# A change to a kernel

A Trainium2 kernel in raw Bass. Each change is traced through the code before it is run; then its result is given, and at the end why.

## The inputs

The reference program's inputs, by name, type and shape:

~~~text
L0_attn_h: float32 [2, 1024, 256]
L0_attn_Wq_c: float32 [256, 64]
L0_attn_Wq_up: float32 [64, 2048]
L0_attn_Wk: float32 [256, 128]
L0_attn_Wv: float32 [256, 128]
L0_attn_W_comp: float32 [4096, 128]
L0_attn_q_norm_w: float32 [128]
L0_attn_k_norm_w: float32 [128]
L0_attn_sink: float32 [16]
L0_attn_Wg: float32 [4, 512, 256]
L0_attn_Wo: float32 [1024, 256]
L0_ffn_weight: float32 [256, 256]
L0_ffn_bias: float32 [256]
~~~

## The kernel

This version passes the check below. Parts that the changes do not touch are left out, as marked.

~~~python
from contextlib import ExitStack
import concourse.bass as bass
import numpy as np
from concourse import mybir
BATCH, SEQ, HID = 2, 1024, 256
HEADS, D, QC = 16, 128, 64
BLK, WIN = 16, 64
ROPE = 64
GROUPS, INTER = 4, 256
CAP = 50.0
P = 128
NT = BATCH * SEQ // P
EARLY = 12
SPREAD = 2.0 ** 3.5
TPB = SEQ // P
NBLK = SEQ // BLK
PAIRS = HEADS // 2
KC = HID // P
VW = D + 1
SPAN = WIN + SEQ
SCALE = float(D) ** -0.5
TAB = 2 * ROPE
MASKED = -1e30
SUB = 8
CHUNKS = BATCH * TPB
# ... lines 26 to 39 left out
def build(nc, h, wqc, wqup, wk, wv, wcomp, qnw, knw, sink, wg, wo, fw, fb, rope_t, block_t, window_t, out):
    f32, bf16, i32 = mybir.dt.float32, mybir.dt.bfloat16, mybir.dt.int32
    f32r, f16 = mybir.dt.float32r, mybir.dt.float16
    ALU, ACT, AX = mybir.AluOpType, mybir.ActivationFunctionType, mybir.AxisListType
# ... lines 44 to 46 left out
    with ctx:
# ... lines 48 to 52 left out
        def sem(name):
            return ctx.enter_context(nc.semaphore(name))
        H = sb("H", [P, NT, HID])
        ident = sb("ident", [P, P])
        rope_s = sb("rope_s", [P, TPB, TAB])
# ... lines 58 to 60 left out
        wqup_p = sb("wqup_p", [P, 2, HEADS * D], f32r)
        xcT = sb("xcT", [P, NT * P], f32r)
        kT = sb("kT", [P, 2, BATCH * SPAN], f16)
        V = sb("V", [P, 2 * NT, VW])
# ... lines 65 to 68 left out
        CW = sb("CW", [P, CHUNKS, HID])
        wqc2 = over("wqc2", [P, 2, KC, 2, QC], f32r)
        wfT = sb("wfT", [P, KC, HID])
        fb_s = sb("fb_s", [P, HID])
        sinkb = sb("sinkb", [P, HEADS])
        e0, e1w, skp, skm = (sb(n, [P, HEADS]) for n in ("e0", "e1w", "skp", "skm"))
        e1 = sb("e1", [P, PAIRS])
        qw, kw, wqk = (sb(n, [P, 1]) for n in ("qw", "kw", "wqk"))
# ... lines 77 to 91 left out
        K = room_K[:, :].rearrange("p (t d) -> p t d", d=D)
# ... lines 93 to 95 left out
        sq = part(room_wg, 0, "p (a d) -> p a d", d=D)
        sqk = part(room_wgT, 0, "p (a d) -> p a d", d=D)
        rt1 = part(room_comp, 2048, "p (a d) -> p a d", HEADS * ROPE, d=ROPE)
        rt2 = part(room_comp, 3072, "p (a d) -> p a d", HEADS * ROPE, d=ROPE)
        wqup_s, rest = (CW[:, TPB * n:TPB * (n + 1), :].rearrange("p a n -> p (a n)") for n in range(2))
        fw_s = part(rest, 0, "p (k n) -> p k n", KC * HID, k=KC)
        wkv_s = part(rest, 512, "p (k n) -> p k n", KC * 2 * D, k=KC)
        wqc_s = part(rest, 1024, "p (k n) -> p k n", KC * QC, k=KC)
        ones = rest[:, 1280:1408]
        tables, window = rest[:, 1408:1408 + P + NBLK], rest[:, 1600:1664]
        fw_a, fw_b = (part(room_comp, 512 * n, "p (k n) -> p k n", KC * HID, k=KC) for n in range(2))
        E = part(room_comp, 0, "p (c a q) -> p c a q", c=2, q=WIN)
        Pm = part(room_wg, 0, "p (c a q) -> p c a q", c=2, q=WIN)
        ao = part(room_wg, 2048, "p (c a d) -> p c a d", c=2, d=D)
        qp = part(room_K, 0, "p (h a d) -> p h a d", h=2, d=D // 2).bitcast(f16)
        qT = part(room_h, 0, "p (h a q) -> p h a q", h=2, q=P // 2).bitcast(f16)
        Ec = part(room_h, 3072, "p (n a) -> p n a", HEADS * NBLK, a=HEADS)
        x1T = part(room_h, 2048, "p (k n) -> p k n", KC * P, k=KC)
# ... lines 114 to 116 left out
        PcT = part(room_wo, 1024, "p (a q) -> p a q", TPB * P, q=P)
        ssk = sb("ssk", [P, NT + 1])
# ... lines 119 to 123 left out
        nx, ny, nu, nt = (sb(n, [P, NT + 2]) for n in ("nx", "ny", "nu", "nt"))
        PS = ctx.enter_context(nc.psum_tensor("PS", [P, 8 * 512], f32))
        def bank(b, n=1):
            return PS[:, 512 * b:512 * (b + n)]
        s_h = [sem(f"s_h{g}") for g in range(4)]
        s_tab, s_blk, s_comp, s_wg, s_wo, s_wk, s_wqc, s_wq, s_small = (sem(n) for n in (
            "s_tab", "s_blk", "s_comp", "s_wg", "s_wo", "s_wk", "s_wqc", "s_wq", "s_small"))
        s_id = sem("s_id")
        s_ps = sem("s_ps")
        s_eva, s_evd = sem("s_eva"), sem("s_evd")
# ... lines 134 to 139 stand in the diff
        s_sm, s_e, s_keep = sem("s_sm"), sem("s_e"), sem("s_keep")
        s_cwa, s_cwd, s_cww, s_cwr = sem("s_cwa"), sem("s_cwd"), sem("s_cww"), sem("s_cwr")
        s_setp, s_sets, s_setd = sem("s_setp"), sem("s_sets"), sem("s_setd")
        p_q, p_sw, p_cs, p_o, p_qt, p_pv, p_ct, p_at, p_xt, p_f = (sem(n) for n in (
            "p_q", "p_sw", "p_cs", "p_o", "p_qt", "p_pv", "p_ct", "p_at", "p_xt", "p_f"))
        a_sq, a_tanh, a_es, a_ec, a_qt, a_ct, a_at, a_xt = (sem(n) for n in (
            "a_sq", "a_tanh", "a_es", "a_ec", "a_qt", "a_ct", "a_at", "a_xt"))
        d_nq, d_nl, g_rs = sem("d_nq"), sem("d_nl"), sem("g_rs")
        d_red, d_qn, d_rope, d_add, d_cmax, d_rc, d_ql, d_ao, d_al, d_fr, d_y = (sem(n) for n in (
            "d_red", "d_qn", "d_rope", "d_add", "d_cmax", "d_rc", "d_ql", "d_ao", "d_al", "d_fr", "d_y"))
        g_mask, g_cn, g_rl, g_x1, g_xb, g_out = (sem(n) for n in ("g_mask", "g_cn", "g_rl", "g_x1", "g_xb", "g_out"))
        s_out, s_qt = sem("s_out"), sem("s_qt")
        s_chain = sem("s_chain")
        def qbank(hf):
            return bank(2 * hf, 2)
        def ffn_bank(mid):
            return bank(7) if mid else bank(6)
        def wait(eng, s, value):
            if value > 0:
                eng.wait_ge(s, value)
        def groups(t):
            return t % TPB + 1
# ... lines 162 to 176 stand in the diff
            return qbank(hf).rearrange("p (a d) -> p a d", d=D)
        def key_parts(g):
            if g == 4:
# ... lines 180 to 199 stand in the diff
            for g in ours(mine, G_CW, 8):
                eng.wait_ge(s_ps, G_CW + g + 1)
                copy(staged[:, 2 * g:2 * g + 2, :], two(G_CW + g)).then_inc(s_cwd if mine else s_cwa, 1)
# ... lines 203 to 212 stand in the diff
            if G_WE <= g < G_CW:
                eng.wait_ge(s_wl, g - G_WE + 1)
                return
            if G_CW <= g < G_FT:
# ... lines 217 to 223 stand in the diff
            for i in range(-1, NT + 2):
                body(i, *(0 <= i + 1 - n < NT for n in range(4)))
        block_ctx = ctx.enter_context(nc.Block())
        @block_ctx.sync
# ... lines 228 to 241 stand in the diff
                    heads = slice(8 * hf, 8 * hf + 8)
                    sp.wait_ge(ready, 2 * t + hf + 1)
                    sp.dma_start(qT[:, n, heads, :], qp[:, n, heads, :].rearrange("p a d -> p (a d)"),
                                 transpose=True).then_inc(s_qt, 16)
            for i in range(-1, NT + 2):
                if i == 0:
                    sp.wait_ge(s_cwa, 5)
                    sp.wait_ge(s_cwd, 3)
                    sp.dma_start(cw_rows, staged.rearrange("p h c -> p (h c)")).then_inc(s_cww, 16)
                if i + 1 < NT:
                    queries(i + 1)
                if i == 0:
                    sp.wait_ge(s_cww, 16)
                    sp.dma_start(CW[:, :, :], cw_rows.rearrange("(g i) (h c) -> (i h) g c", i=SUB, h=HEADS)).then_inc(s_cwr, 16)
                if i >= 2:
                    sp.wait_ge(g_out, i - 1)
                    sp.dma_start(out_v[(i - 2) * P:(i - 1) * P, :], res[:, :]).then_inc(s_out, 16)
            sp.wait_ge(s_out, 16 * NT + 16)
        @block_ctx.tensor
        def _(pe):
# ... lines 262 to 285 stand in the diff
                        for n, (hp, wp) in enumerate(PARTS):
# ... lines 287 to 294 stand in the diff
                                            start=m == k == 0, stop=m == BLK - 1 and k == KC - 1)
            end(last)
            pe.wait_ge(s_wr, 2)
            for g in range(4):
                b = begin(G_XC + g)
                at = (g % 2) * 512
                for k in range(KC):
                    for n, (hp, wp) in enumerate(PARTS):
                        last = nc.tensor.matmul(b, wqc2[:, wp, k, :, :].rearrange("p r n -> p (r n)"),
# ... lines 304 to 309 stand in the diff
                for k in range(KC):
                    for f in range(2):
                        last = nc.tensor.transpose(b[:, (2 * k + f) * P:(2 * k + f + 1) * P],
                                                   wg_s[:, 2 * g + f, k * P:(k + 1) * P], ident[:, :])
                end(last)
            pe.wait_ge(s_kn, 1)
            for g in range(4):
                b = begin(G_KT + g)
                for t in range(4):
                    last = nc.tensor.transpose(b[:, t * P:(t + 1) * P], K[:, 4 * g + t, :], ident[:, :])
                end(last)
            b = begin(G_CKT)
            end(nc.tensor.transpose(b[:, 0:P], K[:, NT, :], ident[:, :]))
# ... lines 323 to 336 stand in the diff
                        for k in range(KC):
                            last = nc.tensor.matmul(b[:, f * HID:(f + 1) * HID], wgT[:, k, hd * P:(hd + 1) * P],
                                                    wo_s[:, (hd // GROUPS) * KC + k, :], start=k == 0, stop=k == KC - 1)
                    end(last)
            def ffn_weights():
                pe.wait_ge(s_fw, 1)
                b = begin(G_FT)
                for k in range(KC):
                    for o in range(KC):
                        last = nc.tensor.transpose(b[:, (2 * k + o) * P:(2 * k + o + 1) * P],
                                                   wfT[:, o, k * P:(k + 1) * P], ident[:, :])
                end(last)
            def value_weights():
# ... lines 350 to 356 stand in the diff
                            last = nc.tensor.matmul(b[:, f * HID:(f + 1) * HID], ckTv[:, kp, :], Weff[:, wp, 2 * g + f, :],
                                                    start=n == 0, stop=n == 2)
                    end(last)
# ... lines 360 to 374 stand in the diff
                    for k in range(KC):
                        last = nc.tensor.transpose(ffn_bank(mid)[:, HID + k * P:HID + (k + 1) * P],
                                                   x1[:, k * P:(k + 1) * P], ident[:, :])
                    last.then_inc(p_xt, 1)
                def feed_forward():
                    pe.wait_ge(a_xt, i - 1)
                    for k in range(KC):
                        last = nc.tensor.matmul(ffn_bank(mid)[:, HID:2 * HID], x1T[:, k, :], wfT[:, k, :],
                                                start=k == 0, stop=k == KC - 1)
                    last.then_inc(p_f, 1)
# ... lines 385 to 391 stand in the diff
                    pe.wait_ge(s_setd, 2)
                if mid:
                    pe.wait_ge(s_qt, 64 * i + 64)
                    at = i * P + (i // TPB) * WIN
                    for u, b in enumerate((6, 4, 5, 6)):
                        wait(pe, *((d_ao, 2 * i), (d_al, 2 * i), (d_al, 2 * i), (a_tanh, 4 * i + 1))[u])
                        c, hf = divmod(u, 2)
                        for n, (kp, qp) in enumerate(PARTS):
                            last = nc.tensor.matmul(bank(b), kT[:, kp, at + c * WIN:at + c * WIN + P],
# ... lines 401 to 405 left out
                    first, n = (i // TPB) * NBLK, SUB * groups(i)
                    for hf in range(2):
                        pe.wait_ge(a_tanh, 4 * i + 2 + hf)
                        nc.tensor.matmul(bank(4 + hf)[:, 0:8 * n], level[:, :], below[:, 8 * hf:8 * hf + 8, NBLK - n:],
                                         start=True, stop=True)
                        for hd in range(8):
                            for kp, qp in PARTS:
                                last = nc.tensor.matmul(bank(4 + hf)[:, hd * n:hd * n + n - 1],
                                                        qT[:, qp, 8 * hf + hd, :], ckTs[:, kp, first:first + n - 1],
# ... lines 415 to 420 left out
                o = bank(7)[:, 0:HID]
                def project_blocks(start, chunks):
                    if 0 in chunks:
                        pe.wait_ge(a_ct, t + 1)
# ... lines 425 to 427 left out
                    for g in chunks:
                        rows = P - HEADS if g == end else P
                        last = nc.tensor.matmul(o, PcT[0:rows, g, :], CW[0:rows, TPB * (t // TPB) + g, :],
                                                start=start and g == 0, stop=not start and g == end)
                    return last
                if proj:
# ... lines 434 to 436 left out
                    wait(pe, d_y, t)
# ... lines 438 to 442 left out
                    pe.wait_ge(d_al, 2 * t + 2)
# ... lines 444 to 454 left out
                def values(c):
                    pe.wait_ge(g_mask, 2 * i + c + 1)
                    if c == 0:
                        pe.wait_ge(a_tanh, 4 * i + 4)
                    else:
                        pe.wait_ge(d_ao, 2 * i + 1)
                    for pr in (3, 4, 5, 0, 1, 2, 6, 7):
                        if c == 0 and pr in (0, 6):
                            pe.wait_ge(a_ec, 2 * i + 1 + pr // 6)
                        pv = bank((4, 6, 5)[pr // 3])[:, (pr % 3) * VW:(pr % 3 + 1) * VW]
                        last = nc.tensor.matmul(pv, Pm[:, c, 2 * pr:2 * pr + 2, :], V[:, 2 * i + c, :],
                                                start=True, stop=True)
                    last.then_inc(p_pv, 1)
                if mid:
                    values(0)
# ... lines 470 to 474 left out
                if mid:
                    values(1)
                def probs_T(n):
                    chunks = range(4 * n, min(4 * n + 4, groups(i)))
                    for g in chunks:
                        last = nc.tensor.transpose(bank(n)[:, (g % 4) * P:(g % 4 + 1) * P],
                                                   Ec[:, SUB * g:SUB * (g + 1), :], ident[:, :])
                    if groups(i) - 1 in chunks:
                        last.then_inc(p_ct, 1)
                def output_T(c):
                    pe.wait_ge(d_ao, 2 * i + c + 1)
                    for pr in range(PAIRS):
                        last = nc.tensor.transpose(bank((2, 4)[c], 2)[:, pr * P:(pr + 1) * P], ao[:, c, pr, :], ident[:, :])
# ... lines 488 to 494 left out
                    if front:
                        pe.wait_ge(d_ql, 2 * i + 4)
                    output_T(0)
                    output_T(1)
            all_steps(step)
        @block_ctx.scalar
        def _(act):
# ... lines 502 to 512 stand in the diff
                act.wait_ge(s_ps, g + 1)
                nc.scalar.mul(dst, src, scale).then_inc(s_eva, 1)
            act.wait_ge(s_wk, 32)
# ... lines 516 to 531 stand in the diff
            for g in range(4):
                act.wait_ge(s_ps, G_XC + g + 1)
                nc.scalar.activation(xcT[0:QC, g * 512:(g + 1) * 512], gbank(G_XC + g)[0:QC, :],
                                     ACT.Copy).then_inc(s_hi, 1)
            act.wait_ge(s_blk, 16)
# ... lines 537 to 543 stand in the diff
            nc.scalar.activation(e0[:, :], skm[:, :], ACT.Exp, scale=-1.0).then_inc(s_e, 1)
            nc.scalar.activation(e1w[:, :], skp[:, :], ACT.Exp).then_inc(s_e, 1)
            for g in range(5):
                act.wait_ge(s_ps, G_KT + g + 1)
                if g == 4:
                    act.wait_ge(s_setd, 1)
                nc.scalar.mul(*key_parts(g)[:2], wqk[:, 0:1]).then_inc(s_hi, 1)
            if by_scalar[G_FS]:
                evac(G_FS, fscale[:, :], gbank(G_FS)[:, 0:1], 1.0 / (HID * HID))
            def output_weights():
                for g in range(8):
                    act.wait_ge(s_ps, G_WE + g + 1)
                    nc.scalar.activation(Weff[:, 0, 2 * g:2 * g + 2, :], two(G_WE + g), ACT.Copy).then_inc(s_wh, 1)
            def step(i, front, mid, proj, ffn):
# ... lines 558 to 563 stand in the diff
                                             qbank(hf).rearrange("p (a d) -> p a d", d=D),
                                             ACT.Square).then_inc(a_sq, 1)
                if ffn:
                    act.wait_ge(p_xt, i - 1)
                    narrow(x1T[:, :, :], ffn_bank(mid)[:, HID:2 * HID].rearrange("p (k n) -> p k n", k=KC), a_xt)
                if i == -1:
                    output_weights()
                if mid:
                    for u, b in enumerate((6, 4, 5, 6)):
                        c, hf = divmod(u, 2)
                        if hf == 0:
                            wait(act, g_mask, 2 * i + c - 1)
                        act.wait_ge(p_sw, 4 * i + u + 1)
                        nc.scalar.activation(E[:, c, 8 * hf:8 * hf + 8, :], bank(b).rearrange("p (a q) -> p a q", q=WIN),
# ... lines 578 to 581 left out
                if mid:
                    if i == 0:
                        evac(G_FT, wfT[:, :, :], two(G_FT))
                    act.wait_ge(d_cmax, i + 1)
                    wait(act, p_ct, i)
                    n = SUB * groups(i)
                    for hd in range(HEADS):
                        last = nc.scalar.activation(Ec[:, 0:n, hd], bank(4 + hd // 8)[:, (hd % 8) * n:(hd % 8 + 1) * n], ACT.Exp,
                                                    bias=mn[:, hd:hd + 1], accum_out=sc[:, hd:hd + 1])
                        if hd % 8 == 7:
                            last.then_inc(a_ec, 1)
# ... lines 593 to 598 stand in the diff
                    value_weights(act, nc.scalar.copy, 0)
                if mid:
                    def output_T(c):
                        act.wait_ge(p_at, 2 * i + c + 1)
                        narrow(aoT[:, 0, :, :, c, :], bank((2, 4)[c], 2).rearrange("p (a r q) -> p a r q", r=2, q=WIN), a_at)
                    act.wait_ge(p_ct, i + 1)
                    n = groups(i)
                    narrow(PcT[:, 0:n, :], bank(0, 2)[:, 0:n * P].rearrange("p (a q) -> p a q", q=P), a_ct)
# ... lines 607 to 612 left out
        def _(dve):
            V_ = nc.vector
            since = [0]
            def link(ins):
                ins.then_inc(s_chain, 1)
                since[0] += 1
                dve.wait_ge(s_chain, since[0])
# ... lines 620 to 624 left out
            def rsqrt_part(n, x, yv, uv, tv):
# ... lines 626 to 628 left out
                elif n == 1:
                    chained(V_.tensor_scalar(yv.bitcast(i32), uv.bitcast(i32), -1.0, float(0x5F3759DF), ALU.mult, ALU.add))
                elif n in (2, 5):
                    chained(V_.tensor_tensor(uv, x, yv, ALU.mult))
                elif n == 3:
                    chained(V_.scalar_tensor_tensor(uv, uv, -0.5, yv, ALU.mult, ALU.mult))
                elif n == 4:
                    chained(V_.scalar_tensor_tensor(yv, uv, 1.5, yv, ALU.add, ALU.mult))
                elif n == 6:
                    chained(V_.tensor_tensor(uv, uv, yv, ALU.mult))
                elif n == 7:
                    chained(V_.tensor_scalar(tv, uv, 0.375, -1.25, ALU.mult, ALU.add))
                elif n == 8:
                    chained(V_.tensor_tensor(uv, uv, tv, ALU.mult))
                else:
                    chained(V_.scalar_tensor_tensor(yv, uv, 1.875, yv, ALU.add, ALU.mult))
# ... lines 645 to 648 left out
            def evac(g, dst, src, scale=None):
                dve.wait_ge(s_ps, g + 1)
                if scale is None:
                    V_.tensor_copy(dst, src).then_inc(s_evd, 1)
                else:
                    V_.tensor_scalar(dst, src, scale, None, ALU.mult).then_inc(s_evd, 1)
            V_.memset(ones[:, :], 1.0).then_inc(s_id, 1)
            windows = V[:, :, :].rearrange("p (b w) d -> p b w d", b=BATCH)
            V_.memset(windows[0:64, :, 1:, D], 1.0)
            V_.memset(windows[64:P, :, :, D], 1.0)
            V_.memset(windows[0:64, :, 0, :], 0.0)
            dve.wait_ge(s_wp, 1)
            V_.tensor_tensor(wkv[:, 1, :, :], wkv_s[:, :, :], wkv[:, 0, :, :].bitcast(f32), ALU.subtract).then_inc(s_wr, 1)
# ... lines 662 to 684 stand in the diff
            dve.wait_ge(s_tab, 32)
            for bt in range(BATCH):
# ... lines 687 to 696 stand in the diff
            V_.tensor_reduce(fsum[:, :], fw_s[:, :, :], AX.XY, ALU.add, apply_absolute_value=True).then_inc(s_fs, 1)
            link(V_.scalar_tensor_tensor(wqk[:, :], qw[:, :], SPREAD ** -0.5, kw[:, :], ALU.mult, ALU.mult))
            link(V_.tensor_scalar(skm[:, :], sinkb[:, :], 0.0, None, ALU.max))
            V_.tensor_tensor(skp[:, :], sinkb[:, :], skm[:, :], ALU.subtract).then_inc(s_sm, 1)
            for g in range(4):
                dve.wait_ge(s_hi, 6 + g)
                hi, src, lo = key_parts(g)
                V_.scalar_tensor_tensor(lo, src, wqk[:, 0:1], hi, ALU.mult, ALU.subtract).then_inc(s_lo, 1)
            dve.wait_ge(s_ps, G_CKT + 1)
            hi, src, lo = key_parts(4)
            link(V_.tensor_scalar(ckTv[:, 0, :], src, kw[:, 0:1], None, ALU.mult))
            V_.scalar_tensor_tensor(ckTv[:, 1, :], src, kw[:, 0:1], ckTv[:, 0, :].bitcast(f32), ALU.mult,
                                    ALU.subtract).then_inc(s_setd, 1)
            dve.wait_ge(s_hi, 10)
            V_.scalar_tensor_tensor(lo, src, wqk[:, 0:1], hi, ALU.mult, ALU.subtract).then_inc(s_lo, 1)
            if not by_scalar[G_FS]:
                evac(G_FS, fscale[:, :], gbank(G_FS)[:, 0:1], 1.0 / (HID * HID))
            copied(dve, G_FS)
            link(V_.tensor_scalar(fthr[:, :], fscale[:, :], 1e-10, 0.5, ALU.add, ALU.mult))
            link(V_.tensor_scalar(fthn[:, :], fthr[:, :], -1.0, None, ALU.mult))
            V_.tensor_scalar(fw_a[:, :, :], fw_s[:, :, :], fthr[:, 0:1], fscale[:, 0:1], ALU.is_gt, ALU.mult)
            link(V_.tensor_scalar(fw_b[:, :, :], fw_s[:, :, :], fthn[:, 0:1], fscale[:, 0:1], ALU.is_lt, ALU.mult))
            V_.tensor_tensor(wfT[:, :, :], fw_a[:, :, :], fw_b[:, :, :], ALU.subtract).then_inc(s_fw, 1)
# ... lines 720 to 724 left out
            left = sinkb
            for n in range(3):
                row = slice(32 * n + 32, 32 * n + 33)
                if n:
                    link(V_.tensor_copy(skh[:, n - 1, :], left[:, :]))
                    link(V_.tensor_tensor(skr[:, n - 1, :], left[:, :], skh[:, n - 1, :], ALU.subtract))
# ... lines 731 to 735 left out
            def weights_rest(*groups):
                for g in groups:
                    dve.wait_ge(s_wh, g + 1)
                    V_.tensor_tensor(Weff[:, 1, 2 * g:2 * g + 2, :], two(G_WE + g),
                                     Weff[:, 0, 2 * g:2 * g + 2, :].bitcast(f32), ALU.subtract).then_inc(s_wl, 1)
            NORM1, NORM2 = HEADS, HEADS + 1
            def step(i, front, mid, proj, ffn):
                first = i == -1
                t = i + 1
                if front:
                    for hf in range(2):
                        dve.wait_ge(a_sq, 2 * t + hf + 1)
                        V_.tensor_reduce(ssq[:, 8 * hf:8 * hf + 8], sq[:, 8 * hf:8 * hf + 8, :], AX.X, ALU.add).then_inc(d_red, 1)
                    dve.wait_ge(d_red, 2 * t + 2)
                    V_.tensor_scalar(nx[:, 0:HEADS], ssq[:, :], SPREAD / D, SPREAD * 1e-6, ALU.mult, ALU.add).then_inc(d_nq, 1)
                if ffn:
                    dve.wait_ge(p_f, i - 1)
                    dve.wait_ge(g_xb, i - 1)
                    wait(dve, g_out, i - 2)
                    V_.tensor_tensor(z[:, :], ffn_bank(mid)[:, HID:2 * HID], x1b, ALU.add).then_inc(d_fr, 1)
# ... lines 756 to 758 left out
                def rope_products(hf):
# ... lines 760 to 762 left out
                    V_.tensor_tensor(q_rope, q_rope, tab[:, :, 0:ROPE].to_broadcast([P, 8, ROPE]), ALU.mult).then_inc(d_rope, 1)
# ... lines 764 to 767 left out
                if mid:
                    dve.wait_ge(p_cs, i + 1)
                    wait(dve, a_ec, 2 * i)
# ... lines 771 to 784 left out
                if front:
                    dve.wait_ge(g_rs, t + 1)
                    for hf in range(2):
                        heads = slice(8 * hf, 8 * hf + 8)
                        dve.wait_ge(d_add, 2 * t + hf + 1)
                        V_.tensor_tensor(by_head(hf), by_head(hf),
                                         ny[:, heads].unsqueeze(2).to_broadcast([P, 8, D]), ALU.mult).then_inc(d_qn, 1)
                if first:
                    weights_rest(5, 6, 7)
                def divide(c):
# ... lines 795 to 801 left out
                    if c == 0:
                        dve.wait_ge(a_ec, 2 * i + 2)
                        wait(dve, g_cn, i)
# ... lines 805 to 807 left out
                    wait(dve, p_at, 2 * i + c - 1)
# ... lines 809 to 814 left out
                def output_rest(c):
                    dve.wait_ge(a_at, 2 * i + c + 1)
                    V_.tensor_tensor(aoT[:, 1, :, :, c, :], bank((2, 4)[c], 2).rearrange("p (a r q) -> p a r q", r=2, q=WIN),
                                     aoT[:, 0, :, :, c, :].bitcast(f32), ALU.subtract).then_inc(d_al, 1)
                def query_rest(hf):
                    heads = slice(8 * hf, 8 * hf + 8)
                    dve.wait_ge(a_qt, 2 * i + 3 + hf)
                    wait(dve, s_qt, 64 * i + 48 + 16 * hf)
                    V_.tensor_tensor(qp[:, 1, heads, :], by_head(hf), qp[:, 0, heads, :], ALU.subtract).then_inc(d_ql, 1)
# ... lines 824 to 828 left out
                if proj:
                    dve.wait_ge(p_o, i)
                    wait(dve, g_x1, i - 1)
                    V_.tensor_tensor(y[:, :], bank(7)[:, 0:HID], H[:, i - 1, :], ALU.add).then_inc(d_y, 1)
                    dve.wait_ge(d_y, i)
                    chained(V_.bn_stats(bns[:, 0, :], y[:, :]))
                if proj or ffn:
# ... lines 836 to 840 left out
                    V_.tensor_scalar(nx[:, HEADS + sets.start:HEADS + sets.stop], mv[:, sets, 1], 1e-5, None,
                                     ALU.add).then_inc(d_nl, 1)
# ... lines 843 to 849 left out
        @block_ctx.gpsimd
        def _(pool):
            G = nc.gpsimd
            G.memset(ident[:, :], 0.0).then_inc(s_setp, 1)
            for bt in range(BATCH):
                last = G.memset(kT[:, :, bt * SPAN:bt * SPAN + WIN], 0.0)
            last.then_inc(s_setp, 1)
# ... lines 857 to 862 stand in the diff
                t = slice(bt * TPB, bt * TPB + TPB)
# ... lines 864 to 870 stand in the diff
            def step(i, front, mid, proj, ffn):
                t = i + 1
                def mask(c):
                    if i == c == 0:
                        pool.wait_ge(s_keep, 1)
                    pool.wait_ge(a_es, 2 * i + c + 1)
                    if c == 0 and front:
                        pool.wait_ge(d_red, 2 * t + 2)
                    wait(pool, p_pv, 2 * i + c - 1)
                    G.tensor_tensor(Pm[:, c, :, :], E[:, c, :, :], keep[:, :, :], ALU.mult).then_inc(g_mask, 1)
                if i == -1:
                    pool.wait_ge(s_setd, 2)
                if front:
                    pool.wait_ge(d_nq, t + 1)
                    G.tensor_tensor(ny[:, 0:HEADS], nx[:, 0:HEADS], nu[:, 0:HEADS], ALU.pow).then_inc(g_rs, 1)
                if mid:
                    mask(0)
                if mid:
                    mask(1)
                    pool.wait_ge(d_rc, i + 1)
                    wait(pool, p_ct, i)
                    n = SUB * groups(i) - 1
                    G.tensor_tensor(Ec[:, 0:n, :], Ec[:, 0:n, :], rc[:, :].unsqueeze(1).to_broadcast([P, n, HEADS]),
                                    ALU.mult).then_inc(g_cn, 1)
                if proj or ffn:
                    both = slice(HEADS if proj else HEADS + 1, HEADS + 2 if ffn else HEADS + 1)
                    pool.wait_ge(d_nl, i)
                    G.tensor_tensor(ny[:, both], nx[:, both], nu[:, both], ALU.pow).then_inc(g_rl, 1)
                    pool.wait_ge(g_rl, i)
                if proj:
                    wait(pool, p_xt, i - 1)
                    G.tensor_scalar(x1[:, :], y[:, :], mv[:, 0, 0:1], ny[:, HEADS:HEADS + 1], ALU.subtract,
                                    ALU.mult).then_inc(g_x1, 1)
                    pool.wait_ge(g_x1, i)
                    wait(pool, d_fr, i - 1)
                    G.tensor_tensor(x1b, x1[:, :], fb_s[:, :], ALU.add).then_inc(g_xb, 1)
                if ffn:
                    pool.wait_ge(s_out, 16 * i - 16)
                    G.tensor_scalar(res[:, :], z[:, :], mv[:, 1, 0:1], ny[:, HEADS + 1:HEADS + 2], ALU.subtract,
                                    ALU.mult).then_inc(g_out, 1)
# ... lines 911 to 928 left out
~~~

## The check

Each version is built for the chip and then run in the instruction-level simulator with its race detector on. The run must end, and the outputs must be finite and agree with the reference within bounds. A version can fail by a data race, a semaphore race, a deadlock, NaN or inf, wrong values, a read of memory that it has not written, or a refusal by the build. The simulator fills memory that was never written with NaN and refuses most reads of bytes that still belong to an earlier tile.

## Change 1, to the kernel above

~~~diff
--- before.py
+++ after.py
@@ -134,6 +134,7 @@
         s_hi, s_lo = sem("s_hi"), sem("s_lo")
         s_wh, s_wl = sem("s_wh"), sem("s_wl")
         s_hh, s_hl, s_wp, s_wr = sem("s_hh"), sem("s_hl"), sem("s_wp"), sem("s_wr")
+        s_kva, s_kvd, s_hp, s_ss, s_up = sem("s_kva"), sem("s_kvd"), sem("s_hp"), sem("s_ss"), sem("s_up")
         s_sq, s_ks, s_kr, s_kn = (sem(n) for n in (
             "s_sq", "s_ks", "s_kr", "s_kn"))
         s_fs, s_fw = sem("s_fs"), sem("s_fw")
@@ -162,15 +163,21 @@
         def scores(t):
             return PS[:, 2048:3072].rearrange("p (b x) -> p b x", b=2)[:, :, 0:8 * SUB * groups(t)].rearrange(
                 "p b (a n) -> p b a n", a=8)
-        NAMES = ("H", 8), ("KV", 8), ("CK", 1), ("XC", 4), ("WG", 8), ("KT", 4), ("CKT", 1), ("FS", 1), \
-            ("WE", 8), ("CW", 8), ("FT", 1)
-        starts = dict(zip((n for n, _ in NAMES), np.cumsum([0] + [c for _, c in NAMES]).tolist()))
-        G_H, G_KV, G_CK, G_XC, G_WG, G_KT, G_CKT, G_FS, G_WE, G_CW, G_FT = starts.values()
+        order = [("H", n) for n in range(4)]
+        for n in (0, 2, 4, 6):
+            order += [("KV", n), ("KV", n + 1)] + [("H", n + 4 + m) for m in range(2) if n < 4]
+        G_H, G_KV = ([order.index((name, n)) for n in range(8)] for name in ("H", "KV"))
+        NAMES = ("CK", 1), ("XC", 4), ("WG", 8), ("KT", 4), ("CKT", 1), ("FS", 1), ("WE", 8), ("CW", 8), ("FT", 1)
+        starts = dict(zip((n for n, _ in NAMES), np.cumsum([16] + [c for _, c in NAMES]).tolist()))
+        G_CK, G_XC, G_WG, G_KT, G_CKT, G_FS, G_WE, G_CW, G_FT = starts.values()
         by_scalar = [g % 2 == 0 or G_WG <= g < G_WG + 8 if g < G_CW else g - G_CW not in (2, 4, 6) for g in range(G_FT + 1)]
+        by_scalar[G_CK] = True
         def gbank(g):
-            return bank(7 if g == G_FT else 4 + (g - G_WE) % 4 if g >= G_WE else g % 8)
+            return bank(7 if g == G_FT else 4 + (g - G_WG) % 4 if g >= G_WG else g % 8)
         def ours(mine, start, n):
             return [g for g in range(n) if by_scalar[start + g] != bool(mine)]
+        def before_in_bank(g):
+            return g - 8 if g < G_WG else g - 4 if g >= G_WG + 4 else max(x for x in range(G_WG) if x % 8 == 4 + g - G_WG)
         def two(g):
             return gbank(g).rearrange("p (k n) -> p k n", k=2)
         def by_head(hf):
@@ -180,20 +187,17 @@
                 return ckTs[:, 0, :], gbank(G_CKT)[:, 0:P], ckTs[:, 1, :]
             at = (g // 2) * SPAN + WIN + (g % 2) * 512
             return kT[:, 0, at:at + 512], gbank(G_KT + g), kT[:, 1, at:at + 512]
-        def keys_values(eng, copy, signal, mine):
-            for g in ours(mine, G_KV, 8):
-                eng.wait_ge(s_ps, G_KV + g + 1)
-                t, kv = 2 * g, gbank(G_KV + g).rearrange("p (t x d) -> p x t d", t=2, x=2)
-                w = V[:, :, 0:D].rearrange("p (t c) d -> p c t d", c=2)
-                n = 1 if (t + 2) % TPB == 0 else 2
-                copy(K[:, t:t + 2, :], kv[:, 0, :, :])
-                copy(w[:, 1, t:t + 2, :], kv[:, 1, :, :])
-                copy(w[64:P, 0, t:t + 2, :], kv[0:64, 1, :, :])
-                copy(w[0:64, 0, t + 1:t + 1 + n, :], kv[64:P, 1, 0:n, :]).then_inc(signal, 1)
+        def keys_values(eng, copy, signal, g):
+            eng.wait_ge(s_ps, G_KV[g] + 1)
+            t, kv = 2 * g, gbank(G_KV[g]).rearrange("p (t x d) -> p x t d", t=2, x=2)
+            w = V[:, :, 0:D].rearrange("p (t c) d -> p c t d", c=2)
+            n = 1 if (t + 2) % TPB == 0 else 2
+            copy(K[:, t:t + 2, :], kv[:, 0, :, :])
+            copy(w[:, 1, t:t + 2, :], kv[:, 1, :, :])
+            copy(w[64:P, 0, t:t + 2, :], kv[0:64, 1, :, :])
+            copy(w[0:64, 0, t + 1:t + 1 + n, :], kv[64:P, 1, 0:n, :]).then_inc(signal, 1)
         def by_block(g):
             return hB[:, :, :, 16 * g:16 * g + 16].rearrange("p k m n -> p k n m")
-        def from_tokens(g):
-            return gbank(G_H + g).rearrange("p (k n m) -> p k n m", k=KC, m=BLK)
         def tokens(part, g):
             return hT[part][:, :, g // 4, (g % 4) * 256:(g % 4) * 256 + 256]
         def value_weights(eng, copy, mine):
@@ -203,10 +207,14 @@
         def copied(eng, g):
             if g < 0:
                 return
-            if g < G_KV:
-                eng.wait_ge(s_hl, g + 1)
+            if g in G_H:
+                eng.wait_ge(s_hl, G_H.index(g) + 1)
                 return
-            for first, n, at in ((G_XC, 4, 1), (G_KT, 5, 5)):
+            if g in G_KV:
+                n = G_KV.index(g)
+                eng.wait_ge(s_kvd if n % 2 else s_kva, n // 2 + 1)
+                return
+            for first, n, at in ((G_XC, 4, 0), (G_KT, 5, 4)):
                 if first <= g < first + n:
                     eng.wait_ge(s_lo, at + g - first + 1)
                     return
@@ -217,7 +225,7 @@
                 eng.wait_ge(s_cwa if by_scalar[g] else s_cwd,
                             sum(by_scalar[x] == by_scalar[g] for x in range(G_CW, g + 1)))
                 return
-            before = [x for x in range(G_KV, g + 1) if not (G_WE <= x < G_FT or G_XC <= x < G_XC + 4 or G_KT <= x < G_KT + 5)]
+            before = [x for x in range(G_CK, g + 1) if not (G_WE <= x < G_FT or G_XC <= x < G_XC + 4 or G_KT <= x < G_KT + 5)]
             eng.wait_ge(s_eva if by_scalar[g] else s_evd, sum(by_scalar[x] == by_scalar[g] for x in before))
         PARTS = ((0, 0), (1, 0), (0, 1))
         def all_steps(body):
@@ -228,14 +236,19 @@
         def _(sp):
             for g in range(4):
                 sp.dma_start(H[:, 4 * g:4 * g + 4, :], h_v[:, 4 * g:4 * g + 4, :]).then_inc(s_h[g], 16)
+            sp.dma_start(qw[:, :], qnw.rearrange("(p a) -> p a", a=1)).then_inc(s_small, 16)
+            sp.dma_start(kw[:, :], knw.rearrange("(p a) -> p a", a=1)).then_inc(s_small, 16)
             sp.dma_start(wcomp_s[:, :, :], wcomp.rearrange("(m p) d -> p m d", p=P)).then_inc(s_comp, 16)
-            sp.dma_start(rope_s[:, :, :], rope_t).then_inc(s_tab, 16)
             for r in range(2):
                 sp.dma_start(wqup_s[r * QC:(r + 1) * QC, :], wqup).then_inc(s_wq, 16)
+            sp.dma_start(rope_s[:, :, :], rope_t).then_inc(s_tab, 16)
             sp.dma_start(wg_s[:, :, :], wg.rearrange("g (f p) i -> p (g f) i", p=P)).then_inc(s_wg, 16)
             sp.dma_start(wo_s[:, :, :], wo.rearrange("(k p) n -> p k n", p=P)).then_inc(s_wo, 16)
             sp.dma_start(fw_s[:, :, :], fw.rearrange("(k p) n -> p k n", p=P)).then_inc(s_small, 16)
             sp.dma_start(window, window_t).then_inc(s_tab, 16)
+            sp.dma_start(tables, block_t).then_inc(s_blk, 16)
+            sp.dma_start(sinkb[:, :], sink.partition_broadcast(P)).then_inc(s_small, 16)
+            sp.dma_start(fb_s[:, :], fb.partition_broadcast(P)).then_inc(s_small, 16)
             def queries(t):
                 wait(sp, p_cs, t)
                 for n, hf, ready in ((0, 0, a_qt), (0, 1, a_qt), (1, 0, d_ql), (1, 1, d_ql)):
@@ -262,24 +275,25 @@
             made = [0]
             def begin(g):
                 assert g == made[0]
-                if g < G_WE:
-                    copied(pe, g - 8)
+                copied(pe, before_in_bank(g))
                 return gbank(g)
             def end(ins):
                 ins.then_inc(s_ps, 1)
                 made[0] += 1
             pe.wait_ge(s_id, 2)
-            for g in range(8):
+            for n in range(12):
+                nc.tensor.transpose(bank(7)[:, 0:P], ident[:, :], ident[:, :])
+            def tokens_T(g):
                 pe.wait_ge(s_h[g // 2], 16)
-                b = begin(G_H + g)
+                b = begin(G_H[g])
                 for k in range(KC):
                     for t in range(2):
                         last = nc.tensor.transpose(b[:, (2 * k + t) * P:(2 * k + t + 1) * P],
                                                    H[:, 2 * g + t, k * P:(k + 1) * P], ident[:, :])
                 end(last)
-            pe.wait_ge(s_wr, 1)
-            for g in range(8):
-                b = begin(G_KV + g)
+            def keys_values_of(g):
+                b = begin(G_KV[g])
+                pe.wait_ge(s_hl, g + 1)
                 for t in (2 * g, 2 * g + 1):
                     at = (t % TPB) * P
                     for k in range(KC):
@@ -287,8 +301,16 @@
                             last = nc.tensor.matmul(b[:, (t % 2) * 2 * D:(t % 2 + 1) * 2 * D], hT[hp][:, k, t // TPB, at:at + P],
                                                     wkv[:, wp, k, :], start=k == n == 0, stop=k == KC - 1 and n == 2)
                 end(last)
+            for name, g in order:
+                if name == "H":
+                    tokens_T(g)
+                else:
+                    if g == 0:
+                        pe.wait_ge(s_wr, 1)
+                    keys_values_of(g)
             b = begin(G_CK)
             pe.wait_ge(s_comp, 16)
+            pe.wait_ge(s_hp, 8)
             for m in range(BLK):
                 for k in range(KC):
                     last = nc.tensor.matmul(b[:, 0:D], hB[:, k, m, :], wcomp_s[:, KC * m + k, :],
@@ -304,6 +326,20 @@
                                                 hT[hp][:, k, g // 2, at:at + 512],
                                                 start=k == n == 0, stop=k == KC - 1 and n == 2)
                 end(last)
+            def queries(t):
+                for hf in range(2):
+                    wait(pe, *((d_al, 2 * t - 3) if hf else (a_ct, t - 1)))
+                    for n in (2 * hf, 2 * hf + 1):
+                        for w in range(2):
+                            last = nc.tensor.matmul(qbank(hf)[:, (n % 2) * 512:(n % 2 + 1) * 512], xcT[:, t * P:(t + 1) * P],
+                                                    wqup_p[:, w, n * 512:(n + 1) * 512], start=w == 0, stop=w == 1)
+                    last.then_inc(p_q, 1)
+            for g in range(G_WG - 8, G_WG):
+                if g % 8 < 4:
+                    copied(pe, g)
+            pe.wait_ge(s_up, 1)
+            pe.wait_ge(s_lo, 4)
+            queries(0)
             pe.wait_ge(s_wg, 16)
             for g in range(8):
                 b = begin(G_WG + g)
@@ -323,14 +359,10 @@
             pe.wait_ge(s_fs, 1)
             b = begin(G_FS)
             end(nc.tensor.matmul(b[:, 0:1], ones[:, :], fsum[:, :], start=True, stop=True))
-            for g in range(G_WE - 8, G_WE):
-                copied(pe, g)
             def output_weights():
                 pe.wait_ge(s_wo, 16)
                 for g in range(8):
                     copied(pe, G_WG + g)
-                    if g >= 4:
-                        copied(pe, G_WE + g - 4)
                     b = begin(G_WE + g)
                     for f in range(2):
                         hd = 2 * g + f
@@ -350,7 +382,6 @@
                 pe.wait_ge(s_setd, 1)
                 for g in range(8):
                     copied(pe, G_WE + g)
-                    copied(pe, G_CW + g - 4)
                     b = begin(G_CW + g)
                     for f in range(2):
                         for n, (kp, wp) in enumerate(PARTS):
@@ -360,15 +391,8 @@
             def step(i, front, mid, proj, ffn):
                 if front:
                     t = i + 1
-                    if t == 0:
-                        pe.wait_ge(s_lo, 5)
-                    for hf in range(2):
-                        wait(pe, *((d_al, 2 * t - 3) if hf else (a_ct, t - 1)))
-                        for n in (2 * hf, 2 * hf + 1):
-                            for w in range(2):
-                                last = nc.tensor.matmul(qbank(hf)[:, (n % 2) * 512:(n % 2 + 1) * 512], xcT[:, t * P:(t + 1) * P],
-                                                        wqup_p[:, w, n * 512:(n + 1) * 512], start=w == 0, stop=w == 1)
-                        last.then_inc(p_q, 1)
+                    if t:
+                        queries(t)
                 if ffn:
                     pe.wait_ge(g_x1, i - 1)
                     wait(pe, d_fr, i - 2)
@@ -385,7 +409,7 @@
                 if ffn and not mid:
                     feed_forward()
                 if i == 0:
-                    pe.wait_ge(s_lo, 10)
+                    pe.wait_ge(s_lo, 9)
                     copied(pe, G_CW + 6)
                     copied(pe, G_CW + 7)
                     pe.wait_ge(s_sets, 1)
@@ -502,11 +526,6 @@
             for n, w in enumerate((wk, wv)):
                 act.dma_start(wkv_s[:, :, n * D:(n + 1) * D], w.rearrange("(k p) n -> p k n", p=P)).then_inc(s_wk, 16)
             act.dma_start(wqc_s[:, :, :], wqc.rearrange("(k p) n -> p k n", p=P)).then_inc(s_wqc, 16)
-            act.dma_start(qw[:, :], qnw.rearrange("(p a) -> p a", a=1)).then_inc(s_small, 16)
-            act.dma_start(kw[:, :], knw.rearrange("(p a) -> p a", a=1)).then_inc(s_small, 16)
-            act.dma_start(sinkb[:, :], sink.partition_broadcast(P)).then_inc(s_small, 16)
-            act.dma_start(fb_s[:, :], fb.partition_broadcast(P)).then_inc(s_small, 16)
-            act.dma_start(tables, block_t).then_inc(s_blk, 16)
             def narrow(dst, src, s):
                 nc.scalar.activation(dst, src, ACT.Copy).then_inc(s, 1)
             def evac(g, dst, src, scale=1.0):
@@ -516,16 +535,16 @@
             nc.scalar.activation(wkv[:, 0, :, :], wkv_s[:, :, :], ACT.Copy).then_inc(s_wp, 1)
             act.wait_ge(s_wqc, 16)
             nc.scalar.activation(wqc2[:, 0, :, :, :], wqc_s.unsqueeze(2).to_broadcast([P, KC, 2, QC]), ACT.Copy).then_inc(s_wp, 1)
-            for g in range(8):
-                act.wait_ge(s_ps, G_H + g + 1)
-                if g % 2 == 0:
-                    nc.scalar.copy(by_block(g), from_tokens(g))
-                nc.scalar.activation(tokens(0, g), two(G_H + g), ACT.Copy).then_inc(s_hh, 1)
-            keys_values(act, nc.scalar.copy, s_eva, 0)
+            for name, g in order:
+                if name == "H":
+                    act.wait_ge(s_ps, G_H[g] + 1)
+                    nc.scalar.activation(tokens(0, g), two(G_H[g]), ACT.Copy).then_inc(s_hh, 1)
+                elif g % 2 == 0:
+                    keys_values(act, nc.scalar.copy, s_kva, g)
             act.wait_ge(s_wq, 32)
             nc.scalar.activation(wqup_p[:, 0, :], wqup_s[:, :], ACT.Copy).then_inc(s_hi, 1)
             for g in range(6, 8):
-                copied(act, G_KV + g)
+                copied(act, G_KV[g])
             nc.scalar.activation(sqk, K[:, 0:NT, :], ACT.Square).then_inc(s_sq, 1)
             if by_scalar[G_CK]:
                 evac(G_CK, K[:, NT, :], gbank(G_CK)[:, 0:D])
@@ -537,7 +556,7 @@
             nc.scalar.activation(level[:, :], tables[:, 0:P], ACT.Copy).then_inc(s_sets, 1)
             nc.scalar.activation(below, tables[:, P:].unsqueeze(1).to_broadcast([P, HEADS, NBLK]),
                                  ACT.Copy).then_inc(s_sets, 1)
-            act.wait_ge(s_ks, 1)
+            act.wait_ge(s_ss, 1)
             for g in range(8):
                 evac(G_WG + g, wgT[:, :, 2 * g * P:2 * g * P + 256], two(G_WG + g))
             act.wait_ge(s_sm, 1)
@@ -558,6 +577,8 @@
                 if front:
                     for hf in range(2):
                         act.wait_ge(p_q, 2 * i + 3 + hf)
+                        if i == -1:
+                            act.wait_ge(s_ps, G_WG + 8)
                         wait(act, d_red, 2 * i + 2)
                         wait(act, p_pv, 2 * i)
                         nc.scalar.activation(sq[:, 8 * hf:8 * hf + 8, :],
@@ -593,6 +614,8 @@
                 if front:
                     for hf in range(2):
                         act.wait_ge(d_qn, 2 * i + 3 + hf)
+                        if i == -1:
+                            act.wait_ge(s_ps, G_CKT + 1)
                         wait(act, s_qt, 64 * i + 16 + 16 * hf)
                         narrow(qp[:, 0, 8 * hf:8 * hf + 8, :], by_head(hf), a_qt)
                 if i == -1:
@@ -662,23 +685,27 @@
             dve.wait_ge(s_wp, 2)
             V_.tensor_tensor(wqc2[:, 1, :, :, :], wqc_s.unsqueeze(2).to_broadcast([P, KC, 2, QC]), wqc2[:, 0, :, :, :].bitcast(f32),
                              ALU.subtract).then_inc(s_wr, 1)
-            for g in range(8):
-                dve.wait_ge(s_hh, g + 1)
-                if g % 2:
-                    V_.tensor_copy(by_block(g), from_tokens(g))
-                V_.tensor_tensor(tokens(1, g), two(G_H + g), tokens(0, g).bitcast(f32), ALU.subtract).then_inc(s_hl, 1)
-            keys_values(dve, V_.tensor_copy, s_evd, 1)
+            for name, g in order:
+                if name == "H":
+                    dve.wait_ge(s_hh, g + 1)
+                    V_.tensor_tensor(tokens(1, g), two(G_H[g]), tokens(0, g).bitcast(f32), ALU.subtract).then_inc(s_hl, 1)
+                elif g % 2:
+                    keys_values(dve, V_.tensor_copy, s_kvd, g)
             dve.wait_ge(s_sq, 1)
-            link(V_.tensor_reduce(ssk[:, 0:NT], sqk, AX.X, ALU.add))
-            dve.wait_ge(s_hi, 1)
-            V_.tensor_tensor(wqup_p[:, 1, :], wqup_s[:, :], wqup_p[:, 0, :].bitcast(f32), ALU.subtract).then_inc(s_lo, 1)
+            V_.tensor_reduce(ssk[:, 0:NT], sqk, AX.X, ALU.add).then_inc(s_ss, 1)
             if not by_scalar[G_CK]:
                 evac(G_CK, K[:, NT, :], gbank(G_CK)[:, 0:D])
             copied(dve, G_CK)
-            link(V_.tensor_tensor(sqk[:, 0, :], K[:, NT, :], K[:, NT, :], ALU.mult))
-            link(V_.tensor_reduce(ssk[:, NT:], sqk[:, 0:1, :], AX.X, ALU.add))
+            link(V_.tensor_tensor(rt1[:, 0:2, :], K[:, NT:, :].rearrange("p t (a d) -> p (t a) d", a=2),
+                                  K[:, NT:, :].rearrange("p t (a d) -> p (t a) d", a=2), ALU.mult))
+            dve.wait_ge(s_ss, 1)
+            link(V_.tensor_reduce(ssk[:, NT:], rt1[:, 0:2, :], AX.XY, ALU.add))
             link(V_.tensor_scalar(nx[:, 0:NT + 1], ssk[:, :], 1.0 / D, 1e-6, ALU.mult, ALU.add))
             rsqrt(*(v[:, 0:NT + 1] for v in (nx, ny, nu, nt)))
+            for g in range(4):
+                dve.wait_ge(s_hi, g + 2)
+                V_.tensor_tensor(xcT[QC:P, g * 512:(g + 1) * 512], gbank(G_XC + g)[0:QC, :],
+                                 xcT[0:QC, g * 512:(g + 1) * 512].bitcast(f32), ALU.subtract).then_inc(s_lo, 1)
             V_.tensor_tensor(K[:, :, :], K[:, :, :], ny[:, 0:NT + 1].unsqueeze(2).to_broadcast([P, NT + 1, D]),
                              ALU.mult).then_inc(s_ks, 1)
             dve.wait_ge(s_ks, 1)
@@ -687,10 +714,6 @@
                 t = slice(bt * TPB, bt * TPB + TPB)
                 chained(V_.tensor_tensor(rt1[:, t, :], K[:, t, 0:ROPE], rope_s[:, :, 0:ROPE], ALU.mult))
             after_link()
-            for g in range(4):
-                dve.wait_ge(s_hi, g + 2)
-                V_.tensor_tensor(xcT[QC:P, g * 512:(g + 1) * 512], gbank(G_XC + g)[0:QC, :],
-                                 xcT[0:QC, g * 512:(g + 1) * 512].bitcast(f32), ALU.subtract).then_inc(s_lo, 1)
             dve.wait_ge(s_kr, 1)
             V_.tensor_tensor(K[:, 0:NT, 0:ROPE], rt1[:, :, :], rt2[:, :, :], ALU.add).then_inc(s_kn, 1)
             dve.wait_ge(s_small, 80)
@@ -857,6 +880,12 @@
             pool.wait_ge(s_setp, 2)
             G.affine_select(out=ident[:, :], in_=ident[:, :], compare_op=ALU.not_equal, fill=1.0,
                             base=0, pattern=[[-1, P]], channel_multiplier=1).then_inc(s_id, 1)
+            for g in range(8):
+                pool.wait_ge(s_hl, g + 1)
+                G.tensor_tensor(by_block(g), *(tokens(n, g).bitcast(f32).rearrange("p k (n m) -> p k n m", m=BLK) for n in range(2)),
+                                ALU.add).then_inc(s_hp, 1)
+            pool.wait_ge(s_hi, 1)
+            G.tensor_tensor(wqup_p[:, 1, :], wqup_s[:, :], wqup_p[:, 0, :].bitcast(f32), ALU.subtract).then_inc(s_up, 1)
             pool.wait_ge(s_tab, 32)
             pool.wait_ge(s_ks, 1)
             for bt in range(BATCH):
@@ -864,7 +893,7 @@
                 G.tensor_tensor(rt2[:, t, 0:32], K[:, t, 32:64], rope_s[:, :, 96:128], ALU.mult)
                 last = G.tensor_tensor(rt2[:, t, 32:64], K[:, t, 0:32], rope_s[:, :, 64:96], ALU.mult)
             last.then_inc(s_kr, 1)
-            pool.wait_ge(s_ps, G_KV + 8)
+            pool.wait_ge(s_ps, G_KV[7] + 1)
             pool.wait_ge(s_e, 1)
             G.tensor_tensor(keep[:, :, :], window.unsqueeze(1).to_broadcast([P, HEADS, WIN]),
                             e0[:, :].unsqueeze(2).to_broadcast([P, HEADS, WIN]), ALU.mult).then_inc(s_keep, 1)
~~~

### Trace

1. Hunks in order.
- Five new semaphores: s_kva, s_kvd, s_hp, s_ss, s_up.
- Group numbering interleaves H and KV. `gbank` gives banks 4 to 7 to every group from G_WG on. `before_in_bank` is new.
- `keys_values` takes one g; `from_tokens` goes; `copied` is rewritten.
- DMAs of qw, kw, tables, sinkb and fb move from the scalar queue to sync.
- PE: 12 dummy transposes into bank 7, interleaved H/KV, a wait on s_hp, `queries(0)` before WG, waits before WE and CW dropped, s_lo 10 becomes 9.
- Scalar: interleaved loop, s_ks becomes s_ss, two extra waits at i == -1.
- Vector: interleaved loop, CK squares go to rt1, the XC residuals move up, the wqup residual leaves.
- Pool: makes hB by adding hi and lo; makes wqup_p[:, 1].

2. Numbering. `order` is H0-3, KV0, KV1, H4, H5, KV2, KV3, H6, H7, KV4-7. So G_H = [0,1,2,3,6,7,10,11] and G_KV = [4,5,8,9,12,13,14,15]. Then CK=16, XC=17-20, WG=21-28, KT=29-32, CKT=33, FS=34, WE=35-42, CW=43-50, FT=51. PE issues in that order, so `assert g == made[0]` holds.

3. Does each `begin` wait for the true previous user of its bank?
- 8 (KV2, bank 0): group 0, s_hl 1. 12 (KV4): group 4, s_kva 1. 14 (KV6): group 6 = H4, s_hl 5. 16 (CK): KV2, s_kva 2. 20 (XC3): KV4, s_kva 3.
- 21 (WG0, bank 4): max x with x%8 == 4 is 20, XC3, s_lo 4. 22 to 24: 13, 14, 15, which are KV5-7. 25 to 28: g-4.
- 35 (WE0): (35-21)%4 = 2, bank 6; before it 31 = KT2, (31-21)%4 = 2. 37: CKT, bank 4. 38: FS, bank 5. These agree.
- FT is forced to bank 7, while 51-4 = 47 lies in bank 6. The last bank 7 user is 48 = CW+5.

4. Is FT therefore unguarded? At i == 0 PE runs `copied(pe, G_CW + 6)` (vector, s_cwd 3) and `copied(pe, G_CW + 7)` (scalar, s_cwa 5). Those are the totals of both streams, so CW+5 is covered. The call site of `ffn_weights` is left out. The old `begin` had no wait for g >= G_WE and FT already used bank 7 after CW+7, so a placement ahead of those waits would have raced in the passing version. The scalar evacuation of FT is also printed under `if i == 0`. No fault is shown.

5. Counts. s_lo loses the wqup increment: XC 1-4, KT 5-8, CKT 9. `copied` uses `(G_XC, 4, 0), (G_KT, 5, 4)`, so KT2 gives 7 and CKT 9. PE's final 9 matches. s_hi keeps wqup 1, XC 2-5, KT 6-9, CKT 10, and the vector waits `g + 2` and `6 + g` still fit. s_eva now counts CK 1, WG 2-9, FS 10, FT 11; `before` starts at G_CK and gives the same. s_small still totals 80, s_tab 32, s_blk 16.

6. Interleaved trips. PE KV0 waits s_hl 1 and s_wr 1; vector signals s_wr before its first H. Scalar runs H0-3, KV0, H4, H5, KV2, H6, H7, KV4, KV6; vector runs the same with KV1, 3, 5, 7. KV4 needs s_hl 5; H4 precedes it on every engine. KV g reads tokens t = 2g, 2g+1, exactly `tokens(., g)`: index g//4, offset (g%4)*256. Last trip: KV7 waits s_hl 8, met after H7. No cycle.

7. Is V complete when `values` reads it? PE waits KV4 at XC3, KV5-7 at WG1-3. s_kva 4 and s_kvd 4 thus reach PE. The memsets touch column D and window 0's lower half, bytes that the copies do not write.

8. hB. Pool waits s_hl g+1, which follows s_hh, so both parts exist. Output [P,2,16,16] matches `"p k (n m) -> p k n m"`. All operands must be in SBUF, since the Trainium skill says GpSimd cannot access PSUM; hT is matmul input, hence SBUF. hi plus lo restores h to about the residual's rounding. PE waits `s_hp, 8` before CK reads hB. The old bodies reading `from_tokens` are gone with their name.

9. wqup_p[:, 1]: pool waits s_hi 1, whose producer scalar waited s_wq 32, then adds s_up. PE waits `s_up, 1` and `s_lo, 4` before `queries(0)`. wqup_s sits in CW, overwritten only by the later load that hangs on s_cww, downstream of PE's wait.

10. `queries(0)` writes banks 0-3 early. Their last groups are 16-19. `range(13, 21)` with g%8 < 4 yields just these: s_eva 1, s_lo 1-3. Everything from WG on uses 4-7, so the q values survive. Step -1 skips the call by `if t:`, so p_q is not doubled.

11. Does early p_q let room reuse run ahead? sq lies in room_wg, with wg_s a possible tenant: scalar waits s_ps 29, WG7 finished. qp lies in room_K: scalar waits s_ps 34, CKT finished, so K has been read. The qT DMA follows a_qt. Scalar's own KT and FS evacuations also come before step -1.

12. sqk and wgT share room_wgT. The reduce of sqk signals s_ss, and scalar waits `s_ss, 1` before WG evacuation. CK squares no longer touch sqk: they use rt1, room_comp from 2048, after `copied(dve, G_CK)`, so wcomp's reader is done. Shapes: K[:, NT:] [P,1,128] becomes [P,2,64], rt1[:, 0:2, :] is the same, and AX.XY leaves [P,1]. The reduce and the square are linked, and `s_ss` is waited before ssk is read in full.

13. Vector cycle? XC residuals wait s_hi 2-5. Scalar reaches XC after sqk (needing KV7 from vector, done earlier) and CK (needing s_hp from pool, which needs only s_hl 8). Pool's s_kr follows s_hi 1 and s_ks, both produced without it. The old XC gap between `after_link()` and s_kr held no needed ordering visible here; `after_link` itself is left out, but it still stands ahead of the add.

14. CKT waits s_lo 5, FS s_lo 6, WE0-3 s_lo 7, 8, 9 and s_eva 10. Scalar's CKT waits s_setd 1, which vector gives after s_ps 34; PE has no wait on s_lo 9 before CKT ends. WE+4 on waits s_wl through `begin`, CW+0 waits s_wl 5, the same amounts as the removed lines.

15. Dummy transposes write bank 7 only from PE; group 7 (H5) is the next user. The Trainium skill says matmuls start and complete in program order, so no other engine meets them. ident is ready by `s_id, 2`.

16. Weighing. No deciding fault appears. The riskiest new access is `queries(0)` writing banks 0-3 and reading xcT and both halves of wqup_p ahead of WG. It is closed by `copied(pe, g)` for 16-19, `pe.wait_ge(s_up, 1)` and `pe.wait_ge(s_lo, 4)`. What remains is unseen aliasing of rooms and the FT call site. The forecast is a pass.

Verdict before the run: it passes the check (chance of passing: 85 in 100).

### Result

The version passed the check. It also gave the right result on a Trainium2 chip.

## Why change 1 passed

A near version failed with a semaphore race:

~~~text
SemaphoreRace: PE (I-485) waits for semaphore $118 s_lo >= 2, which can be met by Pool (I-6059) (incremented it to 1), DVE (I-4784) (incremented it to 2) and also by DVE (I-4784) (incremented it to 2), DVE (I-4786) (incremented it to 3): on hardware the wait may pass after either.
~~~

From that version to this one:

~~~diff
--- before.py
+++ after.py
@@ -135,5 +135,5 @@
         s_wh, s_wl = sem("s_wh"), sem("s_wl")
         s_hh, s_hl, s_wp, s_wr = sem("s_hh"), sem("s_hl"), sem("s_wp"), sem("s_wr")
-        s_kva, s_kvd, s_hp, s_ss = sem("s_kva"), sem("s_kvd"), sem("s_hp"), sem("s_ss")
+        s_kva, s_kvd, s_hp, s_ss, s_up = sem("s_kva"), sem("s_kvd"), sem("s_hp"), sem("s_ss"), sem("s_up")
         s_sq, s_ks, s_kr, s_kn = (sem(n) for n in (
             "s_sq", "s_ks", "s_kr", "s_kn"))
@@ -215,5 +215,5 @@
                 eng.wait_ge(s_kvd if n % 2 else s_kva, n // 2 + 1)
                 return
-            for first, n, at in ((G_XC, 4, 1), (G_KT, 5, 5)):
+            for first, n, at in ((G_XC, 4, 0), (G_KT, 5, 4)):
                 if first <= g < first + n:
                     eng.wait_ge(s_lo, at + g - first + 1)
@@ -338,5 +338,6 @@
                 if g % 8 < 4:
                     copied(pe, g)
-            pe.wait_ge(s_lo, 5)
+            pe.wait_ge(s_up, 1)
+            pe.wait_ge(s_lo, 4)
             queries(0)
             pe.wait_ge(s_wg, 16)
@@ -409,5 +410,5 @@
                     feed_forward()
                 if i == 0:
-                    pe.wait_ge(s_lo, 10)
+                    pe.wait_ge(s_lo, 9)
                     copied(pe, G_CW + 6)
                     copied(pe, G_CW + 7)
@@ -885,5 +886,5 @@
                                 ALU.add).then_inc(s_hp, 1)
             pool.wait_ge(s_hi, 1)
-            G.tensor_tensor(wqup_p[:, 1, :], wqup_s[:, :], wqup_p[:, 0, :].bitcast(f32), ALU.subtract).then_inc(s_lo, 1)
+            G.tensor_tensor(wqup_p[:, 1, :], wqup_s[:, :], wqup_p[:, 0, :].bitcast(f32), ALU.subtract).then_inc(s_up, 1)
             pool.wait_ge(s_tab, 32)
             pool.wait_ge(s_ks, 1)
~~~

The easiest place to break was the move of the `wqup_p[:, 1, :]` residual from the Vector engine to Pool. Vector alone raises `s_lo` after it: 4 XC, 4 KT and 1 CKT, 9 in all, in one program order. Pool's subtraction raises `s_up` instead, and PE takes `pe.wait_ge(s_up, 1)` and `pe.wait_ge(s_lo, 4)` before `queries(0)`.

In the near version Pool's subtraction ended in `.then_inc(s_lo, 1)`, and `copied` used `(G_XC, 4, 1)`, so PE waited `s_lo >= 2` for XC0, likely in the loop `for g in range(G_WG - 8, G_WG)`. Pool's last wait before its increment is `s_hi` 1, and Vector's before XC0 is `s_hi` 2; nothing orders Pool's increment against Vector's. The message lists both ways to 2: Pool (I-6059) then DVE (I-4784), or, with DVE (I-4786), the two Vector increments. The deciding rule comes from the message: different increments must not be able to meet one wait.

By the printed counts that wait still implied XC0 was read, and `s_lo >= 5` needed Pool's increment too, because KT comes behind it on PE. So it looks like an ambiguity, not lost data; no chip run of the near version is shown.

The trace in hindsight. Steps 5, 9 and 10 decided it: `s_lo` recounts to 9, the XC offset to 0, and `s_up` covers the Pool half. But the trace never asked which engines increment each semaphore; step 5 says only "s_lo loses the wqup increment", so the single-writer reason was not stated. Steps 4, 11, 12 and 13 rested partly on left-out lines: the call of `ffn_weights`, the tenants of the rooms, the place of `wcomp_s`, and `after_link`. The pass settles for the simulator that these doubts produce no failure, and the chip run also gave the right result.

To carry over. When an instruction that increments a counting semaphore moves to another engine, list every engine that increments that semaphore. If intermediate counts are waited on and nothing orders the two engines' increments, give the moved one its own semaphore and lower every later count.
